# A change to a kernel

A Trainium2 kernel in raw Bass. Each change is traced through the code before it is run; then its result is given, and at the end why.

## The inputs

The reference program's inputs, by name, type and shape:

~~~text
L0_attn_x: float32 [1, 8192, 512]
L0_attn_wq: float32 [512, 512]
L0_attn_bq: float32 [512]
L0_attn_wk: float32 [512, 512]
L0_attn_bk: float32 [512]
L0_attn_wv: float32 [512, 512]
L0_attn_bv: float32 [512]
L0_attn_wbeta: float32 [512, 16]
L0_attn_bbeta: float32 [16]
L0_attn_wo: float32 [512, 512]
L0_attn_bo: float32 [512]
L0_attn_w1: float32 [512, 2048]
L0_attn_b1: float32 [2048]
L0_attn_w2: float32 [2048, 512]
L0_attn_b2: float32 [512]
L0_attn_ln1_scale: float32 [512]
L0_attn_ln2_scale: float32 [512]
L0_ffn_Win: float32 [512, 64]
L0_ffn_bin_: float32 [64]
L0_ffn_W1: float32 [64, 16]
L0_ffn_b1: float32 [64, 16]
L0_ffn_W2: float32 [64, 16]
L0_ffn_b2: float32 [64]
L0_ffn_Wout: float32 [64, 512]
L0_ffn_bout: float32 [512]
~~~

## The kernel

This version passes the check below. Parts that the changes do not touch are left out, as marked.

~~~python
from contextlib import ExitStack
import concourse.mybir as mybir
import numpy as np
F32 = mybir.dt.float32
F32R = mybir.dt.float32r
ALU = mybir.AluOpType
ACT = mybir.ActivationFunctionType
AX = mybir.AxisListType
P = 128
D = 512
NF = D // P
HEADS, HD = 16, 32
GROUPS = HEADS // 4
DFF = 2048
NM = DFF // P
TOK = 512
NB = TOK // P
SUP = 1024
CH = 32
NC = SUP // CH
NU = GROUPS * NC
TC = TOK // CH
TU = GROUPS * TC
P1, V1, K1, Q1, KT1 = range(5)
B2, P2, V2, K2, Q2 = range(5)
WIDE = 3 * CH
LN_EPS, RMS_EPS, NORM_EPS = 1e-5, 1e-6, 1e-6
SHORT = {"allow_slow_non_contiguous": True}
C_ID, C_GM, C_BD, C_EYE, C_POW, C_END = 0, 128, 192, 196, 228, 244
def shape_constants():
# ... lines 31 to 34 left out
    c[:, C_ID:C_GM] = np.eye(P)
    c[:, C_GM:C_GM + 32] = -1.0 * (j < i)
    c[:, C_GM + 32:C_BD] = j <= i
    c[:, C_BD:C_EYE] = (p // 32)[:, None] == np.arange(4)
    c[:, C_EYE:C_POW] = j == i
    c[:, C_POW:C_POW + 8] = -0.5
    c[:, C_POW + 8:C_END] = 0.5
    return c
PROJ = [("b", 0)] + [(k, g4) for g4 in range(GROUPS) for k in ("v", "q", "k")]
PROJ_AT = {kg: j for j, kg in enumerate(PROJ)}
KINDS = ("v", "q", "k")
H_BANK, X_BANK, WIN_BANK = (3, 4, 3, 5), (5, 4, 3, 4), 5
# ... lines 47 to 63 stand in the diff
    return slots
def macaron(nc, a, consts, out, x1_d, z_d, heads_d, beta_d, lt_d):
    T = a["L0_attn_x"].shape[1]
    NT, NS = T // TOK, T // SUP
    CHUNKS = NS * NC
    NBLK = T // P
    x_v = a["L0_attn_x"].rearrange("a (t b p) d -> (a t) p b d", b=NB, p=P)
    out_v = out.rearrange("a (t b p) d -> (a t) p b d", b=NB, p=P)
    x1_v = x1_d.rearrange("(t b p) d -> t p b d", b=NB, p=P)
# ... lines 73 to 76 left out
    def row(v, n):
        return v.rearrange("(o n) -> o n", o=1).broadcast_to([P, n])
    def flat(v):
        return v.rearrange("p u j -> p (u j)")
    def heads(b):
        return b.rearrange("p h j -> p (h j)")
    with ExitStack() as top:
        def sems(names):
            return [top.enter_context(nc.semaphore(n)) for n in names.split()]
        def sbuf(stack, name, shape, dt=F32):
            return stack.enter_context(nc.sbuf_tensor(name, shape, dt))
        bank = [top.enter_context(nc.psum_tensor(f"bank{i}", [P, 512], F32)) for i in range(8)]
        cst = sbuf(top, "cst", [P, C_END])
        win = sbuf(top, "win", [P, NF, P])
# ... lines 91 to 97 left out
        ident = cst[:, C_ID:C_GM]
        gmask = cst[:, C_GM:C_BD].rearrange("p (s i) -> p s i", s=2)
        bdmask = cst[:, C_BD:C_EYE]
        eye = cst[:, C_EYE:C_POW]
        neg_half, pos_half = cst[:, C_POW:C_POW + 4], cst[:, C_POW + 8:C_POW + 9]
        d_par, o_zb2, a_half, v_fold, done1, done2 = sems("d_par o_zb2 a_half v_fold done1 done2")
        PAR = 16 * 15
        d_x, d_x1, (p_win, p_wout) = sems("d_x0 d_x1"), sems("d_s0 d_s1"), sems("p_win p_wout")
        d_stage = sems(" ".join(f"d_stage{i}" for i in range(8)))
        STAGED2 = 32
        STAGED3 = [48] * 4 + [16] * 4
        with ExitStack() as st:
# ... lines 110 to 113 left out
            bs = sbuf(st, "bs", [P, TC, CH])
            bg1 = [sbuf(st, f"bg{i}", [P, TC, GROUPS]) for i in range(2)]
# ... lines 116 to 118 left out
            stage1 = [flat(b[:, n * TC:(n + 1) * TC, :]) for b in (kbuf, ltb) for n in range(GROUPS)]
            wp = {n: (sbuf(st, f"w{n}_hi", [P, NF, D], F32R), sbuf(st, f"w{n}_lo", [P, NF, D], F32R))
                  for n in KINDS}
            wbeta = rawk[:, 0:TC, :].rearrange("p (k x) c -> p k (x c)", k=NF)
# ... lines 123 to 141 left out
        d_beta, (d_w1,) = sems("d_beta0 d_beta1"), sems("d_w")
        d_hb = {k: sems(" ".join(f"d_hb_{k}{g}" for g in range(GROUPS))) for k in ("k", "vq", "gram")}
        SMALL1 = 16 * 9
        p_xt, p_ht, p_proj, p_gram = sems("p_xt p_ht p_proj p_gram")
        a_y0, a_y1, a_xT, a_hi, a_relu, a_ev, a_sq, a_bd, a_whi, a_wb = sems(
            "a_y0 a_y1 a_xT a_hi a_relu a_ev a_sq a_bd a_whi a_wb")
        v_bn0, v_ag0, v_nm0, v_xb, v_g, v_x1, v_bn1, v_ag1, v_nm1, v_ri, v_h, v_lo = sems(
            "v_bn0 v_ag0 v_nm0 v_xb v_g v_x1 v_bn1 v_ag1 v_nm1 v_ri v_h v_lo")
        v_bs, v_V, v_K, v_nrm, v_rn, v_kn, v_KT, v_kbT, v_lt, v_P, v_wbc, v_wb, v_wlo = sems(
            "v_bs v_V v_K v_nrm v_rn v_kn v_KT v_kbT v_lt v_P v_wbc v_wb v_wlo")
        o_z, o_rs0, o_rs1, o_ri, o_bg, o_pow, o_kb, o_bd = sems("o_z o_rs0 o_rs1 o_ri o_bg o_pow o_kb o_bd")
        def units(g4):
            return slice(g4 * TC, (g4 + 1) * TC)
        def product(e, o, lhs, rhs, first, last):
            e.matmul(o, lhs[0], rhs[0], start=first, stop=False)
            e.matmul(o, lhs[0], rhs[1], start=False, stop=False)
            return e.matmul(o, lhs[1], rhs[0], start=False, stop=last)
# ... lines 159 to 238 left out
        def pe_project(e):
            released = {}
            def bank_free(bk):
                if bk in released:
                    e.wait_ge(*released[bk])
# ... lines 244 to 274 left out
            def project(t, j):
                kind, g4 = PROJ[j]
# ... lines 277 to 342 left out
        def act_project(e):
            def norm0(t, b):
# ... lines 345 to 348 left out
                e.activation(Y[i][:, b, :], X[i][:, b, :], ACT.Identity, bias=nm1[0][:, b:b + 1],
                             scale=rs1[0][:, b:b + 1]).then_inc(a_y0, 1)
            def norm1(t, b):
# ... lines 352 to 355 left out
                e.activation(Y[i][:, b, :], X[i][:, b, :], ACT.Identity, bias=nm1[1][:, b:b + 1],
                             scale=rs1[1][:, b:b + 1]).then_inc(a_y1, 1)
# ... lines 358 to 362 left out
            def h_turned(t, f):
# ... lines 364 to 369 left out
                e.activation(hT1[0][:, f, :], bank[H_BANK[f]][:, :], ACT.Copy,
                             scale=ln1[:, f:f + 1]).then_inc(a_hi, 1)
            def relus(t, *hs):
                for h in hs:
# ... lines 374 to 379 left out
                    e.activation(relu1[h % 2][:, :], bank[WIN_BANK][:, :], ACT.Relu, bias=b1t[:, h:h + 1],
                                 scale=w1t[:, h:h + 1]).then_inc(a_relu, 1)
            def evict(t, j):
                kind, g4 = PROJ[j]
# ... lines 384 to 425 left out
            def spread(t, g4):
                for n in (4 * g4, 4 * g4 + 2):
                    k = n % 4
                    e.wait_ge(v_kbT, 4 * t + g4 + 1)
                    if 16 * t + n >= 4:
                        e.wait_ge(p_gram, 16 * t + n - 3)
                    for h in range(4):
                        m = e.activation(bdk[k][:, :, h, :], rawk[:, 4 * n:4 * n + 4, :], ACT.Copy,
                                         scale=bdmask[:, h:h + 1])
                    m.then_inc(a_bd, 1)
# ... lines 436 to 537 left out
        def dve_project(e):
# ... lines 539 to 642 left out
            def mask(t, n):
# ... lines 644 to 805 left out
        def pool_project(e):
            def deviation0(t):
                e.wait_ge(v_ag0, t + 1)
                e.tensor_scalar(rs1[0][:, :], mv1[0][:, :, 1], LN_EPS, None, ALU.add).then_inc(o_rs0, 1)
# ... lines 810 to 813 left out
            def deviation1(t):
# ... lines 815 to 817 left out
                e.tensor_scalar(rs1[1][:, :], mv1[1][:, :, 1], LN_EPS, None, ALU.add).then_inc(o_rs1, 1)
# ... lines 819 to 823 left out
            def betas(t):
# ... lines 825 to 828 left out
                e.tensor_copy(bg1[t % 2][:, :, :], bs[:, :, 0:GROUPS]).then_inc(o_bg, 1)
            def root(t, g4):
                e.wait_ge(v_nrm, 4 * t + g4 + 1)
                e.tensor_tensor(nrm[:, units(g4)], nrm[:, units(g4)], pos_half.broadcast_to([P, TC]),
                                ALU.pow).then_inc(o_pow, 1)
            def beta_k(t, g4):
# ... lines 835 to 837 left out
                e.tensor_tensor(kbuf[:, u, :], hb[:, K1, u, :],
                                bg1[t % 2][:, :, g4:g4 + 1].broadcast_to([P, TC, HD]), ALU.mult).then_inc(o_kb, 1)
            def spread(t, g4):
                for n in (4 * g4 + 1, 4 * g4 + 3):
                    e.wait_ge(v_kbT, 4 * t + g4 + 1)
                    if 16 * t + n >= 4:
                        e.wait_ge(p_gram, 16 * t + n - 3)
                    e.tensor_tensor(bdk[n % 4][:, :, :, :],
                                    rawk[:, 4 * n:4 * n + 4, :].unsqueeze(2).broadcast_to([P, 4, 4, CH]),
                                    bdmask.unsqueeze(1).unsqueeze(3).broadcast_to([P, 4, 4, CH]),
                                    ALU.mult).then_inc(o_bd, 1)
# ... lines 849 to 855 left out
            for t in range(NT):
# ... lines 857 to 862 left out
                if t:
                    spread(t - 1, 1)
                    beta_k(t - 1, 3)
                    spread(t - 1, 2)
                root(t, 0)
                beta_k(t, 0)
                if t:
                    spread(t - 1, 3)
# ... lines 871 to 877 left out
                spread(t, 0)
            beta_k(NT - 1, 2)
            root(NT - 1, 3)
            spread(NT - 1, 1)
            beta_k(NT - 1, 3)
            spread(NT - 1, 2)
            spread(NT - 1, 3)
        with ExitStack() as st:
            wo = sbuf(st, "wo_hi", [P, NF, D], F32R), sbuf(st, "wo_lo", [P, NF, D], F32R)
# ... lines 887 to 905 stand in the diff
            zb = [sbuf(st, f"zb{i}", [P, D]) for i in range(2)]
            stat2 = [sbuf(st, f"stat2{i}", [P, 6]) for i in range(2)]
            mv2 = [sbuf(st, f"mv2{i}", [P, 2]) for i in range(2)]
# ... lines 909 to 952 stand in the diff
                e.dma_start(bg2[i][:, :, :], beta_d[t]).then_inc(d_hd[i], 16)
            def load_x1(blk):
                i = blk % 2
                if blk >= 2:
                    e.wait_ge(a_y2, blk - 1)
                else:
                    e.wait_ge(v_wolo, 4)
                e.dma_start(x1b[i][:, :], x1_d[blk * P:(blk + 1) * P, :]).then_inc(d_x1b[i], 16)
            def store_z(blk):
                e.wait_ge(v_z, blk + 1)
                e.dma_start(z_d[blk * P:(blk + 1) * P, :], zb[blk % 2][:, :]).then_inc(d_z[blk % 2], 16)
            load_system(0)
            load_tile(0)
            for k in range(NF):
# ... lines 967 to 1088 stand in the diff
                e.wait_ge(p_turn, 8 * s + n + 1)
# ... lines 1090 to 1128 stand in the diff
                if blk >= 2:
                    e.wait_ge(d_z[i], 16 * (blk // 2))
                e.activation(zb[i][:, :], x1b[i][:, :], ACT.Identity, bias=nm2[i][:, 0:1],
                             scale=rs2[i][:, 0:1]).then_inc(a_y2, 1)
# ... lines 1133 to 1220 stand in the diff
                e.bn_stats(stat2[i][:, :], x1b[i][:, :]).then_inc(v_bn2, 1)
                e.wait_ge(v_bn2, blk + 1)
                if blk >= 2:
                    e.wait_ge(a_y2, blk - 1)
                e.bn_aggr(mv2[i][:, :], stat2[i][:, :]).then_inc(v_ag2, 1)
            def shift(blk):
                i = blk % 2
                e.wait_ge(o_rs2, 2 * blk + 2)
                e.scalar_tensor_tensor(nm2[i][:, :], mv2[i][:, 0:1], -1.0, rs2[i][:, :],
                                       ALU.mult, ALU.mult).then_inc(v_nm2, 1)
            def add_out(blk):
# ... lines 1232 to 1301 stand in the diff
                if blk >= 2:
                    e.wait_ge(a_y2, blk - 1)
                e.tensor_scalar(rs2[i][:, :], mv2[i][:, 1:2], LN_EPS, None, ALU.add).then_inc(o_rs2, 1)
                e.wait_ge(o_rs2, 2 * blk + 1)
                e.tensor_tensor(rs2[i][:, :], rs2[i][:, :], neg_half[:, 0:1], ALU.pow).then_inc(o_rs2, 1)
            def add_bo(blk):
                i = blk % 2
                e.wait_ge(a_y2, blk + 1)
# ... lines 1310 to 1340 stand in the diff
            b1m = sbuf(st, "b1m", [P, NM])
            ln2 = sbuf(st, "ln2", [P, NF])
            b2b = sbuf(st, "b2b", [P, D])
            hT3 = sbuf(st, "h2_hi", [P, NF, TOK], F32R), sbuf(st, "h2_lo", [P, NF, TOK], F32R)
            xT3 = sbuf(st, "x2T", [P, NF, TOK])
            Z = [sbuf(st, f"Z{i}", [P, NB, D]) for i in range(2)]
            H = sbuf(st, "H", [P, NB, D])
            gl = [sbuf(st, f"gl{i}", [P, TOK]) for i in range(2)]
            gh = [(sbuf(st, f"gh{i}", [P, TOK], F32R), sbuf(st, f"glo{i}", [P, TOK], F32R)) for i in range(2)]
# ... lines 1350 to 1356 left out
        stage3 = [xT3[:, f, :] for f in range(NF)] + [Z[1][:, b, :] for b in range(NB)]
        pieces3 = []
        for n in range(4):
            c = slice(n * D, (n + 1) * D)
            pieces3 += [(a["L0_attn_w1"][k * P:(k + 1) * P, c], w1[0][:, k, c], w1[1][:, k, c]) for k in range(NF)]
# ... lines 1362 to 1364 left out
        d_H, d_w3 = sems("d_H d_w3")
        SMALL3 = 16 * 3
        p_ht3, p_xt3, p_up, p_down = sems("p_ht3 p_xt3 p_up p_down")
        a_whi3, a_ss, a_hi3, a_xT3, a_gl, a_gh, a_y3, a_relu3 = sems(
            "a_whi3 a_ss a_hi3 a_xT3 a_gl a_gh a_y3 a_relu3")
        v_wlo3, v_ms, v_hs, v_lo3, v_gl, v_x2, v_bn3, v_ag3, v_nm3, v_g3, v_o = sems(
            "v_wlo3 v_ms v_hs v_lo3 v_gl v_x2 v_bn3 v_ag3 v_nm3 v_g3 v_o")
        o_ms, o_zx, o_sb, o_rs3, o_xb3 = sems("o_ms o_zx o_sb o_rs3 o_xb3")
        def sp_dense(e):
# ... lines 1374 to 1379 left out
            def load_x1(t):
                e.wait_ge(p_ht3, 4 * t + 4)
                if t:
                    e.wait_ge(p_xt3, 4 * t)
                e.dma_start(H[:, :, :], x1_v[t]).then_inc(d_H, 16)
# ... lines 1385 to 1395 left out
            for t in range(NT):
                load_x1(t)
# ... lines 1398 to 1404 left out
        def pe_dense(e):
            released = {}
            def bank_free(bk):
                if bk in released:
                    e.wait_ge(*released[bk])
# ... lines 1410 to 1494 left out
        def act_dense(e):
# ... lines 1496 to 1504 left out
            def h_turned(t, f):
# ... lines 1506 to 1511 left out
                e.activation(hT3[0][:, f, :], bank[6 + f % 2][:, :], ACT.Copy, scale=ln2[:, f:f + 1]).then_inc(a_hi3, 1)
# ... lines 1513 to 1522 left out
            def normalize(t, b):
                if b == 0:
                    e.wait_ge(v_nm3, t + 1)
                    if t + 1 < NT:
                        e.wait_ge(p_ht3, 4 * (t + 1) + 4)
                    e.wait_ge(o_zx, 4 * t + 4)
                e.activation(H[:, b, :], Z[t % 2][:, b, :], ACT.Identity, bias=nm3[:, b:b + 1],
                             scale=rs3[:, b:b + 1]).then_inc(a_y3, 1)
# ... lines 1531 to 1538 left out
            def relus(t, *hs):
                for h in hs:
# ... lines 1541 to 1544 left out
                    e.activation(relu3[h % 2][:, :], bank[6][:, :], ACT.Relu, bias=b1t[:, h:h + 1],
                                 scale=w1t[:, h:h + 1]).then_inc(a_relu3, 1)
# ... lines 1547 to 1586 left out
        def dve_dense(e):
# ... lines 1588 to 1619 left out
            def shift(t):
                e.wait_ge(o_rs3, 2 * t + 2)
                e.scalar_tensor_tensor(nm3[:, :], mv3[:, :, 0], -1.0, rs3[:, :], ALU.mult, ALU.mult).then_inc(v_nm3, 1)
# ... lines 1623 to 1683 left out
        def pool_dense(e):
# ... lines 1685 to 1697 left out
            def deviation(t):
                e.wait_ge(v_ag3, t + 1)
                if t:
                    e.wait_ge(a_y3, 4 * t)
                e.tensor_scalar(rs3[:, :], mv3[:, :, 1], LN_EPS, None, ALU.add).then_inc(o_rs3, 1)
                e.wait_ge(o_rs3, 2 * t + 1)
                e.tensor_tensor(rs3[:, :], rs3[:, :], neg_half, ALU.pow).then_inc(o_rs3, 1)
# ... lines 1705 to 1723 left out
        def _(e):
# ... lines 1725 to 1740 left out
        def _(e):
# ... lines 1742 to 1747 left out
        def _(e):
# ... lines 1749 to 1754 left out
        def _(e):
# ... lines 1756 to 1761 left out
        def _(e):
# ... lines 1763 to 1771 left out
def kernel(**inputs):
# ... lines 1773 to 1786 left out
    T = shape[1]
# ... lines 1788 to 1792 left out
    lt_d = nc.dram_tensor("lt_scratch", (T // SUP, P, GROUPS, NC, CH), f32).ap()
# ... lines 1794 to 1796 left out
~~~

## The check

Each version is built for the chip and then run in the instruction-level simulator with its race detector on. The run must end, and the outputs must be finite and agree with the reference within bounds. A version can fail by a data race, a semaphore race, a deadlock, NaN or inf, wrong values, a read of memory that it has not written, or a refusal by the build. The simulator fills memory that was never written with NaN and refuses most reads of bytes that still belong to an earlier tile. The race detector takes semaphore waits and drains, with what follows from them, as order. Queue order serves between TensorE's matmuls and transposes, except in the row-tile case below; on another engine it does not order a compute instruction's write after an earlier compute instruction's read, whatever the distance. It also counts as data races, when nothing orders them, two engines on one PSUM bank and 32-partition quadrant, reads included; two matmuls from different row tiles of one tiling mode into one bank and quadrant; and two Pool instructions in which different Q7 cores both read or both write the same 16 partitions, the cores being counted from each operand's start partition. A wait on an engine's compute instruction covers its earlier compute instructions. Most reads of SBUF or PSUM bytes last written under another tensor's name are refused, padding included.

## Change 1, to the kernel above

~~~diff
--- before.py
+++ after.py
@@ -47,17 +47,18 @@
 TURNS = (("h", 0), ("h", 1), ("x", 0), ("g", 0), ("h", 2), ("g", 1), ("x", 1), ("h", 3),
          ("g", 2), ("x", 2), ("g", 3), ("x", 3))
 def solver_slots():
-    dma, turn = 6144, 1024
-    steps = [("dma", 0, dma)] + [("turn", n, turn) for n in range(CH // 4)]
+    turn = 1024
+    steps = [("turn", n, turn) for n in range(CH // 4)]
     for j in range(1, CH - 1):
         w = 4 * (CH - 1 - j) * j + 64
         steps += [("mul", j, w), ("add", j, w)]
     steps += [("back", n, turn) for n in range(CH // 4)]
-    share = sum(w for _, _, w in steps) / (NC - 2)
+    halves = 2 * (NC - 4) - 2
+    share = sum(w for _, _, w in steps) / halves
     slots, credit, at = [[] for _ in range(2 * NC)], 0, 0
-    for half in range(2 * NC):
-        credit += share / 2
-        while at < len(steps) and (credit > 0 or half >= 2 * NC - 4):
+    for half in range(halves + 1):
+        credit += share
+        while at < len(steps) and (credit > 0 or half == halves):
             credit -= steps[at][2]
             slots[half].append(steps[at][:2])
             at += 1
@@ -887,19 +888,12 @@
             bo = sbuf(st, "bo", [P, D])
             hd = [sbuf(st, f"hd{i}", [P, 5, TU, CH]) for i in range(2)]
             bg2 = [sbuf(st, f"bg2{i}", [P, TC, GROUPS]) for i in range(2)]
-            lt = [sbuf(st, f"lt{i}", [P, NU, CH]) for i in range(2)]
-            sysb = sbuf(st, "sysb", [P, CH, 4, CH])
+            lt = [sbuf(st, f"lt{i}", [P, NU, CH]) for i in range(3)]
+            sysf = sbuf(st, "sysf", [P, CH * (P + 1)])
             tmp = sbuf(st, "tmp", [P, 4, 16 * 15])
-            bdn = [sbuf(st, f"bdn{i}", [P, 4, 4, CH]) for i in range(2)]
-            bdu = [sbuf(st, f"bdu{i}", [P, 4, 4, CH]) for i in range(3)]
-            bdr = [sbuf(st, f"bdr{i}", [P, 4, 4, CH]) for i in range(3)]
-            ur = [sbuf(st, f"ur{i}", [P, 4, 2, HD]) for i in range(2)]
-            op = [sbuf(st, f"op{i}", [P, 4, 2, HD]) for i in range(3)]
-            gt = [sbuf(st, f"gt{i}", [P, 4, CH]) for i in range(3)]
-            psi = [sbuf(st, f"psi{i}", [P, 4, HD]) for i in range(3)]
-            fi = [sbuf(st, f"fi{i}", [P, 4, HD]) for i in range(3)]
-            sT = [sbuf(st, f"sT{i}", [P, 4, HD]) for i in range(2)]
-            oT = [sbuf(st, f"oT{i}", [P, GROUPS, P]) for i in range(2)]
+            nR = [sbuf(st, f"nR{i}", [P, 4, GROUPS, CH]) for i in range(2)]
+            de = [sbuf(st, f"de{i}", [P, GROUPS, HD]) for i in range(2)]
+            sT = [sbuf(st, f"sT{i}", [P, GROUPS, HD]) for i in range(2)]
             oh = [(sbuf(st, f"oT_hi{i}", [P, GROUPS, P], F32R), sbuf(st, f"oT_lo{i}", [P, GROUPS, P], F32R))
                   for i in range(2)]
             x1b = [sbuf(st, f"x1b{i}", [P, D]) for i in range(2)]
@@ -909,44 +903,37 @@
             rs2 = [sbuf(st, f"rs2{i}", [P, 1]) for i in range(2)]
             nm2 = [sbuf(st, f"nm2{i}", [P, 1]) for i in range(2)]
         stage2 = [b[:, :] for b in x1b + zb]
+        sysb = sysf[:, 0:CH * P].rearrange("p (i h j) -> p i h j", i=CH, h=4)
+        diagonal = sysf[:, :].rearrange("p (i x) -> p i x", x=P + 1)[:, :, 0:P].rearrange(
+            "p i (h j) -> p i h j", h=4)[:, :, :, 0]
         SLOTS = solver_slots()
         SOLVES = 2 * (CH - 2)
-        UR, OUT_U, OUT_R = 4, 5, 1
-        OWN, STEP = 2, 4
-        DONE = 3 + STEP
+        B_WO, B_R, B_TURN, B_DELTA, B_STATE, B_OUT = 0, 1, 3, (4, 5), 6, (7, 2)
         (d_bo,) = sems("d_bo")
-        d_hd, d_lt, d_x1b, d_z = sems("d_hd0 d_hd1"), sems("d_lt0 d_lt1"), sems("d_xb0 d_xb1"), sems("d_z0 d_z1")
-        p_turn, p_back, p_prod, p_outr, p_outu, p_step, p_acr, p_wo = sems(
-            "p_turn p_back p_prod p_outr p_outu p_step p_acr p_wo")
-        a_wohi, a_sys, a_lt, a_bdn, a_op, a_y2, a_ohi = sems("a_wohi a_sys a_lt a_bdn a_op a_y2 a_ohi")
-        v_wolo, v_sol, v_ur, v_fi, v_gt, v_psi, v_state, v_oT, v_bn2, v_ag2, v_nm2, v_z = sems(
-            "v_wolo v_sol v_ur v_fi v_gt v_psi v_state v_oT v_bn2 v_ag2 v_nm2 v_z")
-        o_sol, o_B, o_bdr, o_bdu, o_rs2, o_yb, o_olo = sems("o_sol o_B o_bdr o_bdu o_rs2 o_yb o_olo")
-        def ready_block(c, lag):
-            blk, at = divmod(c - DONE - lag, 4)
-            return (blk, at) if 0 <= blk < NBLK else (None, at)
+        d_hd, d_lt, d_x1b, d_z = sems("d_hd0 d_hd1"), sems("d_lt0 d_lt1 d_lt2"), sems("d_xb0 d_xb1"), sems("d_z0 d_z1")
+        p_turn, p_back, p_R, p_delta, p_state, p_o, p_wo = sems("p_turn p_back p_R p_delta p_state p_o p_wo")
+        a_wohi, a_sys, a_lt, a_R, a_delta, a_state, a_y2, a_ohi = sems(
+            "a_wohi a_sys a_lt a_R a_delta a_state a_y2 a_ohi")
+        v_wolo, v_sol, v_olo, v_bn2, v_ag2, v_nm2, v_z = sems("v_wolo v_sol v_olo v_bn2 v_ag2 v_nm2 v_z")
+        o_s0, o_sol, o_B, o_rs2, o_yb = sems("o_s0 o_sol o_B o_rs2 o_yb")
         def solver_steps(c, half, *kinds):
             s = c // NC + 1
             if s >= NS:
                 return []
             return [(s, kind, n) for kind, n in SLOTS[2 * (c % NC) + half] if kind in kinds]
-        def unit(b, c, n):
-            return b.rearrange("p (g c) j -> p g c j", g=GROUPS)[:, :, c % n, :]
-        def wide(bk, n):
-            return bank[bk][:, n * WIDE:(n + 1) * WIDE].rearrange("p (s j) -> p s j", s=3)
-        def narrow(bk):
-            return bank[bk][:, 0:4 * WIDE].rearrange("p (g s j) -> p g s j", g=4, s=3)
+        def heads_at(c):
+            h, l = hd[(c // TC) % 2], lt[(c // NC) % 3]
+            return (lambda r, k, n: h[r, k, n * TC + c % TC, :]), (lambda r, n: l[r, n * NC + c % NC, :])
         def sp_delta(e):
             def load_system(s):
-                if s >= 2:
-                    e.wait_ge(a_bdn, (s - 1) * NC)
-                e.dma_start(lt[s % 2][:, :, :].rearrange("p (g c) i -> p g c i", g=GROUPS),
-                            lt_d[s]).then_inc(d_lt[s % 2], 16)
+                if s >= 3:
+                    e.wait_ge(p_delta, (s - 2) * NC)
+                e.dma_start(lt[s % 3][:, :, :].rearrange("p (g c) i -> p g c i", g=GROUPS),
+                            lt_d[s]).then_inc(d_lt[s % 3], 16)
             def load_tile(t):
                 i = t % 2
                 if t >= 2:
-                    e.wait_ge(p_outu, TC * (t - 1))
-                    e.wait_ge(v_gt, TC * (t - 1))
+                    e.wait_ge(p_o, TC // 4 * (t - 1))
                 e.dma_start(hd[i][:, P2:Q2 + 1, :, :], heads_d[t]).then_inc(d_hd[i], 16)
                 if t >= 2:
                     e.wait_ge(o_B, 4 * (t - 1))
@@ -967,122 +954,148 @@
                 e.dma_start(stage2[k], a["L0_attn_wo"][k * P:(k + 1) * P, :]).then_inc(d_stage[k], 16)
             e.dma_start(bo[:, :], row(a["L0_attn_bo"], D)).then_inc(d_bo, 16)
             load_tile(1)
-            for c in range(CHUNKS + STEP + 6):
-                blk, at = ready_block(c, -2)
-                if at == 0 and blk is not None:
-                    load_x1(blk)
-                blk, at = ready_block(c, 6)
-                if at == 0 and blk is not None:
-                    store_z(blk)
-                for half in range(2):
-                    for s, _, _ in solver_steps(c, half, "dma"):
-                        load_system(s)
-                if c % TC == 2 and c // TC >= 1 and c // TC + 1 < NT:
+            load_system(1)
+            load_x1(0)
+            for c in range(CHUNKS + 9):
+                blk, at = divmod(c, 4)
+                if at == 0 and c % NC == 0 and c // NC + 2 < NS:
+                    load_system(c // NC + 2)
+                if at == 1 and 0 <= blk - 2 < NBLK:
+                    store_z(blk - 2)
+                if at == 2 and c % TC == 2 and 1 <= c // TC < NT - 1:
                     load_tile(c // TC + 1)
+                if at == 3 and blk + 1 < NBLK:
+                    load_x1(blk + 1)
         def pe_delta(e):
             released = {}
             def bank_free(bk):
                 if bk in released:
                     e.wait_ge(*released[bk])
             def turn_system(s, n):
-                bk = 2 + n % 2
                 if n == 0:
-                    e.wait_ge(d_lt[s % 2], 16 * (s // 2 + 1))
-                bank_free(bk)
+                    e.wait_ge(d_lt[s % 3], 16 * (s // 3 + 1))
+                bank_free(B_TURN)
                 for i in range(4):
-                    m = e.transpose(bank[bk][:, i * P:(i + 1) * P], lt[s % 2][:, :, 4 * n + i], ident)
+                    m = e.transpose(bank[B_TURN][:, i * P:(i + 1) * P], lt[s % 3][:, :, 4 * n + i], ident)
                 m.then_inc(p_turn, 1)
-                released[bk] = a_sys, 8 * s + n + 1
+                released[B_TURN] = a_sys, 8 * s + n + 1
             def turn_back(s, n):
-                bk = 2 + n % 2
                 if n == 0:
                     e.wait_ge(v_sol, SOLVES * (s + 1))
-                    if s == 0:
-                        e.wait_ge(o_sol, SOLVES)
-                bank_free(bk)
+                    e.wait_ge(o_sol, (SOLVES + 1) * (s + 1))
+                bank_free(B_TURN)
                 for i in range(4):
-                    m = e.transpose(bank[bk][:, i * P:(i + 1) * P],
+                    m = e.transpose(bank[B_TURN][:, i * P:(i + 1) * P],
                                     sysb[:, 4 * n + i, :, :].rearrange("p h j -> p (h j)"), ident)
                 m.then_inc(p_back, 1)
-                released[bk] = a_lt, 8 * s + n + 1
+                released[B_TURN] = a_lt, 8 * s + n + 1
             def solver(c, half):
                 for s, kind, n in solver_steps(c, half, "turn", "back"):
                     if kind == "turn":
                         turn_system(s, n)
                     else:
                         turn_back(s, n)
-            def products(c):
-                k, h = c % 2, hd[(c // TC) % 2]
-                e.wait_ge(a_bdn, c + 1)
-                bank_free(UR)
-                e.wait_ge(o_B, 4 * (c // TC) + 4)
-                for n in range(4):
-                    m = e.matmul(wide(UR, n), heads(bdn[k][:, n, :, :]), h[:, V2:Q2 + 1, n * TC + c % TC, :],
-                                 start=True, stop=True)
-                m.then_inc(p_prod, 1)
-                released[UR] = v_ur, c + 1
-            def within(c):
-                k, h = c % 3, hd[(c // TC) % 2]
-                e.wait_ge(o_bdr, c + 1)
-                bank_free(OUT_R)
-                for n in range(4):
-                    m = e.matmul(wide(OUT_R, n), heads(bdr[k][:, n, :, :]), h[:, B2:V2 + 1, n * TC + c % TC, :],
-                                 start=True, stop=True)
-                m.then_inc(p_outr, 1)
-                released[OUT_R] = v_gt, c + 1
-                e.wait_ge(o_bdu, c + 1)
-                bank_free(OUT_U)
-                for n in range(4):
-                    m = e.matmul(wide(OUT_U, n), heads(bdu[k][:, n, :, :]), h[:, B2:V2 + 1, n * TC + c % TC, :],
-                                 start=True, stop=True)
-                m.then_inc(p_outu, 1)
-                released[OUT_U] = a_op, c + 1
-            def tiles(bk, lhsT, rhs):
-                for n in range(4):
+            def tiles(out, lhsT, rhs, first):
+                for n in range(GROUPS):
                     for h in range(4):
                         r = slice(32 * h, 32 * h + 32)
-                        m = e.matmul(bank[bk][r, n * 32:(n + 1) * 32], lhsT[r, n, :], rhs[r, n, :],
-                                     start=True, stop=True)
+                        m = e.matmul(out[r, n, :], lhsT(r, n), rhs(r, n), start=first and n == 0, stop=True,
+                                     skip_group_check=True)
                 return m
-            def step(c):
-                e.wait_ge(v_fi, c + 1)
-                e.wait_ge(v_state, c + 1)
-                tiles(6, fi[c % 3], sT[c % 2]).then_inc(p_step, 1)
-            def across(c):
-                e.wait_ge(v_gt, c + 1)
-                bank_free(7)
-                tiles(7, sT[c % 2], gt[c % 3]).then_inc(p_acr, 1)
-                released[7] = v_oT, c + 1
-            def out_product(blk, f):
+            def place(bk, c):
+                return bank[bk][:, c % 4 * P:(c % 4 + 1) * P].rearrange("p (n d) -> p n d", n=GROUPS)
+            def key_product(c):
+                unit, system = heads_at(c)
+                if c % 4 == 0:
+                    s, t = c // NC, c // TC
+                    e.wait_ge(a_lt, 8 * s + 8)
+                    e.wait_ge(d_hd[t % 2], 32 * (t // 2 + 1))
+                    bank_free(B_R)
+                m = tiles(place(B_R, c), lambda r, n: unit(r, K2, n), system, c % 4 == 0)
+                if c % 4 == 3:
+                    m.then_inc(p_R, 1)
+                    released[B_R] = a_R, c // 4 + 1
+            def value_product(c):
+                unit, system = heads_at(c)
+                bk = B_DELTA[(c // 4) % 2]
+                if c % 4 == 0:
+                    bank_free(bk)
+                    released[bk] = a_delta, c + 4
+                tiles(place(bk, c), system, lambda r, n: unit(r, V2, n), c % 4 == 0)
+            def delta(c):
+                e.wait_ge(a_R, c // 4 + 1)
+                if c:
+                    e.wait_ge(a_state, c)
+                else:
+                    e.wait_ge(o_s0, 1)
+                tiles(place(B_DELTA[(c // 4) % 2], c), lambda r, n: nR[(c // 4) % 2][r, c % 4, n, :],
+                      lambda r, n: sT[c % 2][r, n, :], False).then_inc(p_delta, 1)
+            def state(c):
+                unit, _ = heads_at(c)
+                e.wait_ge(a_delta, c + 1)
+                e.wait_ge(o_B, 4 * (c // TC) + 4)
+                tiles(place(B_STATE, 0), lambda r, n: unit(r, B2, n), lambda r, n: de[c % 2][r, n, :],
+                      c == 0).then_inc(p_state, 1)
+            def outputs(c):
+                bk = B_OUT[(c // 4) % 2]
+                return bank[bk][:, :].rearrange("p (n t) -> p n t", n=GROUPS)[:, :, c % 4 * CH:(c % 4 + 1) * CH]
+            def out_state(c):
+                unit, _ = heads_at(c)
+                bk = B_OUT[(c // 4) % 2]
+                if c % 4 == 0:
+                    bank_free(bk)
+                    released[bk] = v_olo, c // 4 + 1
+                tiles(outputs(c), lambda r, n: sT[c % 2][r, n, :], lambda r, n: unit(r, Q2, n), c % 4 == 0)
+            def out_delta(c):
+                unit, _ = heads_at(c)
+                m = tiles(outputs(c), lambda r, n: de[c % 2][r, n, :], lambda r, n: unit(r, P2, n), False)
+                if c % 4 == 3:
+                    m.then_inc(p_o, 1)
+            def out_product(blk, third):
                 i = blk % 2
-                if f == 0:
-                    e.wait_ge(o_olo, blk + 1)
-                    bank_free(0)
-                m = product(e, bank[0][:, :], (oh[i][0][:, f, :], oh[i][1][:, f, :]),
-                            (wo[0][:, f, :], wo[1][:, f, :]), f == 0, f == NF - 1)
-                if f == NF - 1:
+                if third == 0:
+                    e.wait_ge(v_olo, blk + 1)
+                    bank_free(B_WO)
+                    if blk == 0:
+                        e.wait_ge(v_wolo, 4)
+                for k in range(4 * third, 4 * third + 4):
+                    f, (x, y) = k // 3, ((0, 0), (0, 1), (1, 0))[k % 3]
+                    m = e.matmul(bank[B_WO][:, :], oh[i][x][:, f, :], wo[y][:, f, :], start=k == 0, stop=k == 11)
+                if third == 2:
                     m.then_inc(p_wo, 1)
-                    released[0] = v_z, blk + 1
+                    released[B_WO] = v_z, blk + 1
             e.wait_ge(done1, 5)
             for n in range(CH // 4):
                 turn_system(0, n)
             for n in range(CH // 4):
                 turn_back(0, n)
-            e.wait_ge(v_wolo, 4)
-            for c in range(CHUNKS + STEP + 6):
-                own, past = 0 <= c - OWN < CHUNKS, 0 <= c - STEP < CHUNKS
-                if past:
-                    step(c - STEP)
+            for c in range(4):
+                key_product(c)
+            for c in range(4):
+                value_product(c)
+            for c in range(CHUNKS + 4):
+                blk, at = divmod(c, 4)
+                nxt = 4 * blk + 4
+                more = nxt < CHUNKS
                 if c < CHUNKS:
-                    products(c)
-                if past:
-                    across(c - STEP)
-                if own:
-                    within(c - OWN)
-                blk, f = ready_block(c, 2)
-                if blk is not None:
-                    out_product(blk, f)
+                    delta(c)
+                    out_state(c)
+                if at == 0 and more:
+                    key_product(nxt)
+                    key_product(nxt + 1)
+                if at and blk:
+                    out_product(blk - 1, at - 1)
                 solver(c, 0)
+                if c < CHUNKS:
+                    state(c)
+                    out_delta(c)
+                if at == 0 and more:
+                    key_product(nxt + 2)
+                    key_product(nxt + 3)
+                elif more:
+                    value_product(nxt + at - 1)
+                    if at == 3:
+                        value_product(nxt + 3)
                 solver(c, 1)
         def act_delta(e):
             def system_in(s, n):
@@ -1090,39 +1103,36 @@
                 if s:
                     e.wait_ge(p_back, 8 * s)
                 e.activation(sysb[:, 4 * n:4 * n + 4, :, :].rearrange("p i h j -> p (i h j)"),
-                             bank[2 + n % 2][:, :], ACT.Copy).then_inc(a_sys, 1)
+                             bank[B_TURN][:, :], ACT.Copy).then_inc(a_sys, 1)
             def system_out(s, n):
                 e.wait_ge(p_back, 8 * s + n + 1)
-                e.activation(lt[s % 2][:, :, 4 * n:4 * n + 4].rearrange("p u i -> p i u"),
-                             bank[2 + n % 2][:, :].rearrange("p (i u) -> p i u", i=4), ACT.Copy).then_inc(a_lt, 1)
+                e.activation(lt[s % 3][:, :, 4 * n:4 * n + 4].rearrange("p u i -> p i u"),
+                             bank[B_TURN][:, :].rearrange("p (i u) -> p i u", i=4), ACT.Copy).then_inc(a_lt, 1)
             def solver(c, half):
                 for s, kind, n in solver_steps(c, half, "turn", "back"):
                     if kind == "turn":
                         system_in(s, n)
                     else:
                         system_out(s, n)
-            def spread(c):
-                s, k = c // NC, c % 2
-                e.wait_ge(a_lt, 8 * s + 8)
-                if c >= 2:
-                    e.wait_ge(p_prod, c - 1)
-                src = unit(lt[s % 2][:, :, :], c, NC)
-                for h in range(4):
-                    m = e.activation(bdn[k][:, :, h, :], src, ACT.Copy, scale=bdmask[:, h:h + 1])
-                m.then_inc(a_bdn, 1)
-            def outputs(c):
-                r = c % 3
-                e.wait_ge(p_outu, c + 1)
-                if c >= 3:
-                    e.wait_ge(v_oT, c - 2)
-                    e.wait_ge(v_psi, c - 2)
-                e.activation(op[r][:, :, :, :], narrow(OUT_U)[:, :, B2:P2 + 1, :], ACT.Copy).then_inc(a_op, 1)
+            def keys(blk):
+                e.wait_ge(p_R, blk + 1)
+                if blk >= 2:
+                    e.wait_ge(p_delta, 4 * (blk - 1))
+                e.activation(nR[blk % 2][:, :, :, :].rearrange("p c n j -> p (c n j)"), bank[B_R][:, :],
+                             ACT.Copy, scale=-1.0).then_inc(a_R, 1)
+            def delta(c):
+                e.wait_ge(p_delta, c + 1)
+                e.activation(heads(de[c % 2][:, :, :]), bank[B_DELTA[(c // 4) % 2]][:, c % 4 * P:(c % 4 + 1) * P],
+                             ACT.Copy).then_inc(a_delta, 1)
+            def state(c):
+                e.wait_ge(p_state, c + 1)
+                e.activation(heads(sT[(c + 1) % 2][:, :, :]), bank[B_STATE][:, 0:P], ACT.Copy).then_inc(a_state, 1)
             def high(blk):
                 i = blk % 2
-                e.wait_ge(v_oT, 4 * blk + 4)
+                e.wait_ge(p_o, blk + 1)
                 if blk >= 2:
                     e.wait_ge(p_wo, blk - 1)
-                e.activation(oh[i][0][:, :, :], oT[i][:, :, :], ACT.Copy).then_inc(a_ohi, 1)
+                e.activation(heads(oh[i][0][:, :, :]), bank[B_OUT[i]][:, :], ACT.Copy).then_inc(a_ohi, 1)
             def normalize(blk):
                 i = blk % 2
                 e.wait_ge(v_nm2, blk + 1)
@@ -1133,88 +1143,51 @@
             e.wait_ge(done1, 5)
             for n in range(CH // 4):
                 system_in(0, n)
-            for n in range(CH // 4):
-                system_out(0, n)
             for k in range(NF):
                 e.wait_ge(d_stage[k], STAGED2 + 16)
                 e.activation(wo[0][:, k, :], stage2[k], ACT.Copy).then_inc(a_wohi, 1)
-            spread(0)
-            for c in range(CHUNKS + STEP + 6):
-                if c + 1 < CHUNKS:
-                    spread(c + 1)
+            for n in range(CH // 4):
+                system_out(0, n)
+            keys(0)
+            for c in range(CHUNKS + 4):
+                blk, at = divmod(c, 4)
+                if c < CHUNKS:
+                    delta(c)
+                if at == 0 and blk:
+                    high(blk - 1)
+                if at == 1 and 4 * blk + 4 < CHUNKS:
+                    keys(blk + 1)
                 solver(c, 0)
-                if 0 <= c - OWN < CHUNKS:
-                    outputs(c - OWN)
-                blk, at = ready_block(c, 0)
-                if at == 0 and blk is not None:
-                    high(blk)
+                if c < CHUNKS:
+                    state(c)
+                if at == 2 and blk < NBLK:
+                    normalize(blk)
                 solver(c, 1)
-                blk, at = ready_block(c, -2)
-                if at == 2 and blk is not None:
-                    normalize(blk)
         def dve_delta(e):
-            N = sysb[:, :, :, :].rearrange("p i h j -> p h i j")
+            N = sysb.rearrange("p i h j -> p h i j")
             def solve(s, kind, j):
-                hs = slice(0, 4) if s else slice(0, 3)
-                nh, rows, n = hs.stop, CH - 1 - j, SOLVES * s + 2 * (j - 1)
-                tt = tmp[:, :, 0:rows * j].rearrange("p h (i k) -> p h i k", i=rows)
+                rows, n = CH - 1 - j, SOLVES * s + 2 * (j - 1)
+                tt = tmp[:, 0:3, 0:rows * j].rearrange("p h (i k) -> p h i k", i=rows)
                 if kind == "mul":
                     if j == 1:
                         e.wait_ge(a_sys, 8 * s + 8)
                     else:
                         e.wait_ge(v_sol, n)
-                    e.tensor_tensor(tt[:, hs], N[:, hs, j + 1:CH, j:j + 1].broadcast_to([P, nh, rows, j]),
-                                    N[:, hs, j:j + 1, 0:j].broadcast_to([P, nh, rows, j]),
+                    e.tensor_tensor(tt, N[:, 0:3, j + 1:CH, j:j + 1].broadcast_to([P, 3, rows, j]),
+                                    N[:, 0:3, j:j + 1, 0:j].broadcast_to([P, 3, rows, j]),
                                     ALU.mult).then_inc(v_sol, 1)
                 else:
                     e.wait_ge(v_sol, n + 1)
-                    e.tensor_tensor(N[:, hs, j + 1:CH, 0:j], N[:, hs, j + 1:CH, 0:j], tt[:, hs],
+                    e.tensor_tensor(N[:, 0:3, j + 1:CH, 0:j], N[:, 0:3, j + 1:CH, 0:j], tt,
                                     ALU.add).then_inc(v_sol, 1)
             def solver(c, half):
                 for s, kind, j in solver_steps(c, half, "mul", "add"):
                     solve(s, kind, j)
-            def add_products(c):
-                k, h = c % 2, hd[(c // TC) % 2]
-                e.wait_ge(p_prod, c + 1)
-                if c >= 2:
-                    e.wait_ge(o_bdu, c - 1)
-                e.tensor_tensor(ur[k][:, :, :, :], narrow(UR)[:, :, 0:2, :],
-                                h[:, V2:K2 + 1, :, :].rearrange("p s (g c) j -> p g s c j", g=GROUPS)[:, :, :, c % TC, :],
-                                ALU.add).then_inc(v_ur, 1)
-            def transition(c):
-                r, h = c % 3, hd[(c // TC) % 2]
-                pr = narrow(OUT_R)
-                e.wait_ge(p_outr, c + 1)
-                if c >= 3:
-                    e.wait_ge(p_step, c - 2)
-                e.tensor_tensor(fi[r][:, :, :], eye.unsqueeze(1).broadcast_to([P, 4, HD]), pr[:, :, B2, :],
-                                ALU.subtract).then_inc(v_fi, 1)
-                if c >= 3:
-                    e.wait_ge(p_acr, c - 2)
-                e.tensor_tensor(gt[r][:, :, :], unit(h[:, Q2, :, :], c, TC), pr[:, :, P2, :],
-                                ALU.subtract).then_inc(v_gt, 1)
-            def turn_psi(c):
-                r = c % 3
-                e.wait_ge(a_op, c + 1)
-                if c >= 3:
-                    e.wait_ge(v_state, c - 1)
-                e.transpose(psi[r][:, :, :], op[r][:, :, B2, :]).then_inc(v_psi, 1)
-            def new_state(c):
-                k = c % 2
-                e.wait_ge(p_step, c + 1)
-                e.wait_ge(v_psi, c + 1)
-                if c:
-                    e.wait_ge(p_acr, c)
-                e.tensor_tensor(sT[1 - k][:, :, :], bank[6][:, 0:P].rearrange("p (g d) -> p g d", g=4),
-                                psi[c % 3][:, :, :], ALU.add).then_inc(v_state, 1)
-            def add_across(c):
-                i = (c // 4) % 2
-                e.wait_ge(p_acr, c + 1)
-                if c % 4 == 0 and c >= 8:
-                    e.wait_ge(o_olo, c // 4 - 1)
-                e.tensor_tensor(oT[i][:, :, (c % 4) * CH:(c % 4 + 1) * CH],
-                                bank[7][:, 0:P].rearrange("p (g d) -> p g d", g=4), op[c % 3][:, :, P2, :],
-                                ALU.add).then_inc(v_oT, 1)
+            def low(blk):
+                i = blk % 2
+                e.wait_ge(a_ohi, blk + 1)
+                e.tensor_tensor(heads(oh[i][1][:, :, :]), bank[B_OUT[i]][:, :], heads(oh[i][0][:, :, :]),
+                                ALU.subtract).then_inc(v_olo, 1)
             def statistics(blk):
                 i = blk % 2
                 e.wait_ge(d_x1b[i], 16 * (blk // 2 + 1))
@@ -1232,70 +1205,53 @@
                 i = blk % 2
                 e.wait_ge(p_wo, blk + 1)
                 e.wait_ge(o_yb, blk + 1)
-                e.tensor_tensor(zb[i][:, :], bank[0][:, :], zb[i][:, :], ALU.add).then_inc(v_z, 1)
+                e.tensor_tensor(zb[i][:, :], bank[B_WO][:, :], zb[i][:, :], ALU.add).then_inc(v_z, 1)
             e.wait_ge(done1, 5)
-            e.memset(sT[0][:, :, :], 0.0).then_inc(v_state, 1)
             for j in range(1, CH - 1):
                 solve(0, "mul", j)
                 solve(0, "add", j)
             for k in range(NF):
                 e.wait_ge(a_wohi, k + 1)
                 e.tensor_tensor(wo[1][:, k, :], stage2[k], wo[0][:, k, :], ALU.subtract).then_inc(v_wolo, 1)
-            for c in range(CHUNKS + STEP + 6):
-                own, past = 0 <= c - OWN < CHUNKS, 0 <= c - STEP < CHUNKS
-                if past:
-                    new_state(c - STEP)
-                if c < CHUNKS:
-                    add_products(c)
-                blk, at = ready_block(c, 6)
-                if at == 0 and blk is not None:
-                    add_out(blk)
+            for c in range(CHUNKS + 8):
+                blk, at = divmod(c, 4)
+                if at == 0 and 0 <= blk - 2 < NBLK:
+                    add_out(blk - 2)
+                if at == 0 and 0 <= blk - 1 < NBLK:
+                    low(blk - 1)
                 solver(c, 0)
-                if own:
-                    transition(c - OWN)
-                if past:
-                    add_across(c - STEP)
+                if at == 1 and blk < NBLK:
+                    statistics(blk)
+                if at == 2 and blk < NBLK:
+                    shift(blk)
                 solver(c, 1)
-                if own:
-                    turn_psi(c - OWN)
-                blk, at = ready_block(c, -2)
-                if at == 1 and blk is not None:
-                    statistics(blk)
-                elif at == 2 and blk is not None:
-                    shift(blk)
         def pool_delta(e):
-            def solve0(j):
-                rows = CH - 1 - j
+            def solve(s, kind, j):
+                rows, n = CH - 1 - j, (SOLVES + 1) * s + 2 * j - 1
                 N = sysb[:, :, 3, :]
                 tt = tmp[:, 3, 0:rows * j].rearrange("p (i k) -> p i k", i=rows)
-                if j == 1:
-                    e.wait_ge(a_sys, 8)
+                if kind == "mul":
+                    if j == 1:
+                        e.wait_ge(a_sys, 8 * s + 8)
+                        e.memset(diagonal, 1.0).then_inc(o_sol, 1)
+                    else:
+                        e.wait_ge(o_sol, n)
+                    e.tensor_tensor(tt, N[:, j + 1:CH, j:j + 1].broadcast_to([P, rows, j]),
+                                    N[:, j:j + 1, 0:j].broadcast_to([P, rows, j]), ALU.mult).then_inc(o_sol, 1)
                 else:
-                    e.wait_ge(o_sol, 2 * (j - 1))
-                e.tensor_tensor(tt, N[:, j + 1:CH, j:j + 1].broadcast_to([P, rows, j]),
-                                N[:, j:j + 1, 0:j].broadcast_to([P, rows, j]), ALU.mult).then_inc(o_sol, 1)
-                e.wait_ge(o_sol, 2 * j - 1)
-                e.tensor_tensor(N[:, j + 1:CH, 0:j], N[:, j + 1:CH, 0:j], tt, ALU.add).then_inc(o_sol, 1)
+                    e.wait_ge(o_sol, n + 1)
+                    e.tensor_tensor(N[:, j + 1:CH, 0:j], N[:, j + 1:CH, 0:j], tt, ALU.add).then_inc(o_sol, 1)
+            def solver(c, half):
+                for s, kind, j in solver_steps(c, half, "mul", "add"):
+                    solve(s, kind, j)
             def scale_keys(t, g4):
                 i, u = t % 2, units(g4)
                 if g4 == 0:
                     e.wait_ge(d_hd[i], 32 * (t // 2 + 1))
                     if t >= 2:
-                        e.wait_ge(p_outu, TC * (t - 1))
+                        e.wait_ge(p_o, TC // 4 * (t - 1))
                 e.tensor_tensor(hd[i][:, B2, u, :], hd[i][:, K2, u, :],
                                 bg2[i][:, :, g4:g4 + 1].broadcast_to([P, TC, HD]), ALU.mult).then_inc(o_B, 1)
-            def spread(c):
-                k, r3 = c % 2, c % 3
-                e.wait_ge(v_ur, c + 1)
-                mask = bdmask.unsqueeze(1).unsqueeze(3).broadcast_to([P, 4, 4, CH])
-                if c >= 3:
-                    e.wait_ge(p_outr, c - 2)
-                e.tensor_tensor(bdr[r3][:, :, :, :], ur[k][:, :, 1, :].unsqueeze(2).broadcast_to([P, 4, 4, CH]),
-                                mask, ALU.mult).then_inc(o_bdr, 1)
-                if c >= 3:
-                    e.wait_ge(p_outu, c - 2)
-                e.tensor_tensor(bdu[r3][:, :, :, :], ur[k][:, :, 0, :].unsqueeze(2).broadcast_to([P, 4, 4, CH]),
-                                mask, ALU.mult).then_inc(o_bdu, 1)
             def deviation(blk):
                 i = blk % 2
                 e.wait_ge(v_ag2, blk + 1)
@@ -1310,31 +1266,24 @@
                 if blk == 0:
                     e.wait_ge(d_bo, 16)
                 e.tensor_tensor(zb[i][:, :], zb[i][:, :], bo[:, :], ALU.add).then_inc(o_yb, 1)
-            def low(blk):
-                i = blk % 2
-                e.wait_ge(a_ohi, blk + 1)
-                if blk >= 2:
-                    e.wait_ge(p_wo, blk - 1)
-                e.tensor_tensor(oh[i][1][:, :, :], oT[i][:, :, :], oh[i][0][:, :, :], ALU.subtract).then_inc(o_olo, 1)
             e.wait_ge(done1, 5)
+            e.memset(sT[0][:, :, :], 0.0).then_inc(o_s0, 1)
             for j in range(1, CH - 1):
-                solve0(j)
+                solve(0, "mul", j)
+                solve(0, "add", j)
             for g4 in range(GROUPS):
                 scale_keys(0, g4)
-            for c in range(CHUNKS + STEP + 6):
-                if c < CHUNKS:
-                    spread(c)
-                blk, at = ready_block(c, 0)
-                if at == 0 and blk is not None:
-                    low(blk)
+            for c in range(CHUNKS):
+                blk, at = divmod(c, 4)
+                solver(c, 0)
+                if at == 1:
+                    deviation(blk)
+                elif at == 3:
+                    add_bo(blk)
                 nxt = c // TC + 1
                 if nxt < NT and c % TC in (9, 10, 13, 14):
                     scale_keys(nxt, (9, 10, 13, 14).index(c % TC))
-                blk, at = ready_block(c, -2)
-                if at == 1 and blk is not None:
-                    deviation(blk)
-                elif at == 3 and blk is not None:
-                    add_bo(blk)
+                solver(c, 1)
         with ExitStack() as st:
             w1 = sbuf(st, "w1_hi", [P, NF, DFF], F32R), sbuf(st, "w1_lo", [P, NF, DFF], F32R)
             w2 = sbuf(st, "w2_hi", [P, NM, D], F32R), sbuf(st, "w2_lo", [P, NM, D], F32R)
~~~

### Trace

1. Inventory, in diff order.
- `solver_slots`: drops the "dma" step; 54 halves share the work, the last of them index 53.
- Buffers: `lt` goes to three, `sysf`/`sysb`/`diagonal` replace `sysb`, `nR` and `de` are new; `bdn`, `bdu`, `bdr`, `ur`, `op`, `gt`, `psi`, `fi`, `oT` go.
- Banks: 0 out product, 1 keys, 3 turns, 4/5 delta, 6 state, 7/2 outputs. New semaphores `d_lt2 p_R p_delta p_state p_o a_R a_delta a_state v_olo o_s0`.
- SP: new load and store positions. PE: new chunk recurrence. ACT: evictions of R, delta, state, `high`. DVE: three heads per system, `low`. Pool: head 3 of every system, the diagonal, `sT[0]`.

2. Space. Per partition the removals are 16 KiB (eight 2 KiB spreads), 2 (`ur`), 3 (`op`), 4.5 (`gt`, `psi`, `fi`) and 4 (`oT`): 29.5 KiB. The additions are 16 KiB (`lt`), 128 bytes (`sysf`), 4 KiB (`nR`) and 1 KiB (`de`). The total falls by about 8 KiB.

3. Diagonal. `sysf` has 32*129 = 4128 columns; element (i, h) is at 129i + 32h, and `sysb[i,h,j]` at 128i + 32h + j, so j = i. The largest is 31*129 + 96 = 4095, so the unwritten tail is untouched. Does the memset race the DVE solve? DVE touches rows above j with columns 0 to j, and row j with columns below j: strictly below the diagonal. The bytes are disjoint. Against ACT, Pool first waits `a_sys, 8 * s + 8`; PE's `turn_back` waits `o_sol, (SOLVES + 1) * (s + 1)`, which includes the memset.

4. `o_sol` arithmetic. SOLVES = 60, 61 increments per system. For j=1 the add waits 61s+2: memset and mul. For j=2 the mul waits 61s+3: memset, mul, add. The last reaches 61s+61. Is `tmp` rewritten at s=1, j=1 before the final add of s=0 read it? `a_sys` 16 needs ACT's `system_in(1)`, which waits `p_back, 8 * s`; PE's turn back waited for 60 and 61. Ordered, for DVE as well.

5. Algebra. Formerly U = V + LᵀV was formed by `add_products`; the unit diagonal now supplies V. R is Kᵀ·lt, [dk, i]; `nR` is its negative with `scale=-1.0`; delta is ltᵀV + nRᵀS. State adds Bᵀ·delta, [dk, dv]. Output is SᵀQ + deltaᵀP, equal to the old Sᵀ(Q − RᵀP) + UᵀP. The beta factor stays in B2. Values agree.

6. Written bits. `tiles` uses partitions 32h for both operands and output, so row tile h writes only quadrant h, and no two row tiles meet in one quadrant. `start=first and n == 0` fires once per h and clears that quadrant of the bank. In bank 4, `value_product(0)` clears, chunks 1 to 3 find clear bits and overwrite, then `delta(c)` adds. In banks 7/2 `out_state` at c%4 == 0 clears, and `out_delta` adds to columns just written. Bank 6 clears only at c == 0, then accumulates as the state requires. The Trainium skill's PSUM page states exactly this clear and add rule, per bank and quadrant.

7. Bank conflicts, first trips. PE `delta(1)` writes bank 4, which ACT's `delta(0)` reads; PE waits `a_state, c` = 1, and ACT issues state(0) after delta(0), so the read is covered. `state(1)` writes bank 6 after `a_delta` 2, issued after ACT state(0). Bank 5 gets `value_product(4)` at c=1; bank 4 returns at `value_product(8)` after `a_delta` 4. `key_product(4)` waits `a_R` 1 for bank 1. Bank 7 returns at c=8 after `v_olo` 1, and `low` waits `a_ohi`, so ACT and DVE do not read it together. Bank 3 waits on each eviction through `released[B_TURN]`. Bank 0 waits `v_z`.

8. SBUF overwrites. `de[c%2]`: ACT waits `p_delta` c+1, and PE issued out_delta(c-2) before it. `sT[(c+1)%2]`: `p_state` c+1 follows the reads by delta(c-1) and out_state(c-1). `nR`: `keys(2)` waits `p_delta` 4. `sT[0]` is zeroed with `o_s0`, awaited before delta(0). For `oh[i][1]`, the removed Pool wait on `p_wo` looks missing in DVE's `low`; yet `low` waits `a_ohi, blk + 1`, and `high` waited `p_wo, blk - 1`, which carries it.

9. Reloads. `lt[0]` is loaded for s=3 after `p_delta` 32: all readings by chunks 0 to 31, key and value products included, precede that on PE. Tile 2 waits `p_o` 4, blocks 0 to 3, that is chunks 0 to 15; Pool's reads of K2 precede through `o_B`. `scale_keys(2)` waits the same `p_o`. Two DMAs on one `d_hd` are awaited at the full 32.

10. Does the solver finish in time? Last slot with work is half 53, chunk 26 half 1. At c=28 PE calls `key_product(32)`, wanting `a_lt` 16; turn backs of system 1 were already issued. `load_system(1)` is in the prelude, and system 2 is loaded at c=0.

11. Deadlock in a middle block, blk=5. PE c=20 `delta`; ACT `delta(20)`, `high(4)`; DVE `add_out(3)`, `low(4)`; PE c=21 `out_product(4, 0)` waits `v_olo` 5. DVE `statistics(5)` at c=21 needs x1 block 5, loaded at SP c=19. Pool `deviation(5)` at 21, DVE `shift(5)` at 22, ACT `normalize(5)` at 22 after store 3, issued at SP c=21 once `v_z` is 4. Each wait points to work earlier in its engine's order. Turn backs wait on DVE and Pool steps in the same or an earlier half; those engines block only on deltas, loads or normalizations already issued.

12. Start and tail. ACT copies `wo` between system in and out, depending only on DMAs. PE runs CHUNKS+4, reaching out_product of the last block; DVE CHUNKS+8, reaching `add_out(NBLK-1)` at c = CHUNKS+4; SP stores it at CHUNKS+5. SP's wait on phase 1 lies in lines left out; no changed line bears on it.

13. Legality. `low` has one PSUM input and an SBUF output; Pool touches SBUF only; ACT evicts to SBUF. `out_product` covers k = 0 to 11 with start at 0 and stop at 11. `skip_group_check=True` is a builder option the shown lines use only here.

14. Weighing. No fault was found. The riskiest new access is PE's `delta(c)` in a bank ACT has just read, closed by `e.wait_ge(a_state, c)`; second is the diagonal memset beside the DVE solve, closed by disjoint bytes. A pass is forecast.

Verdict before the run: it passes the check (chance of passing: 83 in 100).

### Result

The version passed the check. It also gave the right result on a Trainium2 chip.

## Why change 1 passed

A near version failed with a data race:

~~~text
RaceCondition: Single-core race (core 0)
READ(zb1) without proper synchronization with prior op WRITE(zb1) which is DVE instruction #2582, but this READ is only synchronized with DVE instructions through #2581.
Prior Instruction I-13778 : DVE TensorTensor wait:S[o_yb]>=64 out=[dt.float32@zb1_set:[[512, 128], [1, 512]]] in=[dt.float32@bank0_set:[[512, 128], [1, 512]], dt.float32@zb1_set:[[512, 128], [1, 512]]] op=AluOpType.add  update:S[v_z]++1
Current Instruction I-13781 : DVE TensorTensor wait:S[o_yb]>=64 out=[dt.float32@zb1_set:[[512, 128], [1, 512]]] in=[dt.float32@bank0_set:[[512, 128], [1, 512]], dt.float32@zb1_set:[[512, 128], [1, 512]]] op=AluOpType.add  update:S[v_z]++1
~~~

From that version to this one:

~~~diff
--- before.py
+++ after.py
@@ -1226,5 +1226,4 @@
                     shift(blk)
                 solver(c, 1)
-            add_out(NBLK - 1)
         def pool_delta(e):
             def solve(s, kind, j):
~~~

The last output block is where the loop bounds could most easily be off. DVE runs `for c in range(CHUNKS + 8)` and calls `add_out(blk - 2)` when `at == 0`. CHUNKS is four times NBLK, so `add_out(NBLK - 1)` falls at c = CHUNKS + 4, inside the range, and each block is added once.

The near version called `add_out(NBLK - 1)` again after the loop. The waits `o_yb` >= 64 and index zb1 fit NBLK = 64 and block 63. Both calls wait only on `p_wo` and `o_yb`, at the same values, which the second call finds already met. `zb[i]` is both input and output, so I-13781 reads zb1 while DVE has not waited for the `v_z` increment of I-13778: the message finds the read ordered only through #2581, not write #2582. The rule comes from the message. The Trainium skill's VectorE page says that AWS's compiler likewise treats a same-engine read-after-write as needing a semaphore.

With the line gone, zb1 is read next by the store, which waits `v_z, blk + 1`. A second add would also have added bank 0 twice, and SP's store, released at `v_z` 64, could overlap it; these effects were not run.

Elsewhere, `delta(c)` is kept right by `a_state, c`, and reuse of banks 7 and 2 by `v_olo`.

The trace in hindsight. The forecast was right. Step 12 decided the point on which the near version broke: it places `add_out(NBLK-1)` at c = CHUNKS + 4 within DVE's CHUNKS + 8 trips, with the store at CHUNKS + 5. Steps 6 to 9 close the written bits, banks and reused buffers with quoted waits.

One clause of step 11 is too narrow: it says that DVE and Pool block only on deltas, loads or normalizations, but DVE's `low` waits on `a_ohi` and `add_out` on `p_wo`. Both come from `high` and `out_product` calls that do not wait on the turn backs that follow them, so the step's conclusion stands. 

The pass settles two open doubts: SP's phase-1 wait in left-out lines (step 12) and the builder's acceptance of `skip_group_check=True` (step 13).

To carry over. When a software-pipelined loop's lags and trip count change, work out the trip on which each engine handles the last block and check that no epilogue call repeats it; a repeated in-place add carries waits that are already met and so orders nothing.
